# Output path of the gated FFN block: the residual sum moves out of `x2` into separate buffers, stored per token tile with one semaphore per tile

A Trainium2 kernel in raw Bass, reviewed for correctness before it was run.

## The reference

~~~python
import numpy as np
import jax
import jax.numpy as jnp
def _softmax(x, axis=-1):
    return jax.nn.softmax(x, axis=axis)
def _gelu(x):
    return jax.nn.gelu(x, approximate=True)
def _silu(x):
    return jax.nn.silu(x)
def _sigmoid(x):
    return jax.nn.sigmoid(x)
def _layernorm(x, axis=-1, eps=1e-05):
    m = jnp.mean(x, axis=axis, keepdims=True)
    v = jnp.var(x, axis=axis, keepdims=True)
    return (x - m) / jnp.sqrt(v + eps)
def _scatter_add(tgt, idx, src, axis=0):
    return tgt.at[idx].add(src)
def _segment_sum(src, seg, n):
    return jax.ops.segment_sum(src, seg, n)
kernel_name = 'mk_flamingo_gated_d1_seqx_r4_fe795e'
def setup_inputs(seed: int=0):
    np.random.seed(seed)
    _w = jnp.asarray
    def _rec_inputs():
        import jax
        import jax.numpy as jnp
        _rk = jax.random.key(seed)
        x = -0.0003929 + 0.9999 * jax.random.normal(jax.random.fold_in(_rk, 1), (8, 256, 512), jnp.float32)
        _lenS = 256 - jax.random.randint(jax.random.fold_in(_rk, 7), (8,), 0, max(1, 256 // 4) + 1, jnp.int32)
        _lenS2 = 256 - jax.random.randint(jax.random.fold_in(_rk, 8), (8,), 0, max(1, 256 // 4) + 1, jnp.int32)
        _ctx_2048P = jax.random.normal(jax.random.fold_in(_rk, 11), (8, 16, 512), jnp.float32)
        _ctx_2048c = jax.random.dirichlet(jax.random.fold_in(_rk, 511), 0.3 * jnp.ones((16,), jnp.float32), (8, 256))
        _ctx_2048t = jnp.einsum('bsk,bkd->bsd', _ctx_2048c, _ctx_2048P)
        _ctx_2048t = _ctx_2048t * jax.lax.rsqrt(jnp.mean(jnp.square(_ctx_2048t)) + 1e-12) * 0.953939
        ctx_2048 = -0.000514642 + 1.00011 * (_ctx_2048t + 0.3 * jax.random.normal(jax.random.fold_in(_rk, 611), (8, 256, 512), jnp.float32))
        _validS = jnp.arange(256)[None, :] < _lenS[:, None]
        _validS2 = jnp.arange(256)[None, :] < _lenS2[:, None]
        _causal = jnp.tril(jnp.ones((256, 256), dtype=bool))
        mask_BxSxS2_ff0 = jnp.where(jnp.ones((8, 256, 256), dtype=bool), 0.0, -1000000000.0).astype(jnp.float32)
        _g = jax.random.normal(jax.random.fold_in(_rk, 9001), (2, 1), jnp.float32)
        _g = jnp.sign(_g) * jnp.maximum(jnp.abs(_g), 1.0) + (_g == 0) * 1.0
        g_xattn = _g[0]
        g_ffn = _g[1]
        return (x, ctx_2048, mask_BxSxS2_ff0, g_xattn, g_ffn)
    x, ctx_2048, mask_BxSxS2_ff0, g_xattn, g_ffn = _rec_inputs()
    def _L0_xattn_setup():
        import jax, jax.numpy as jnp
        import numpy as np
        NUM_HEADS = 16
        EPS = 1e-08
        def _dyn_quant(x):
            s = jnp.maximum(jnp.max(jnp.abs(x), axis=-1, keepdims=True) / 127.0, EPS)
            q = jnp.clip(jnp.round(x / s), -127.0, 127.0)
            return (q, s)
        def _quant_weight(w):
            s = jnp.maximum(jnp.max(jnp.abs(w), axis=1, keepdims=True) / 127.0, EPS)
            q = jnp.clip(jnp.round(w / s), -127.0, 127.0)
            return (q, s)
        def _w8a8_linear(x, w, b):
            qx, sx = _dyn_quant(x)
            qw, sw = _quant_weight(w)
            y = jnp.einsum('bnc,oc->bno', qx, qw) * (sx * sw[:, 0])
            return y + b
        key = jax.random.key(seed)
        ks = jax.random.split(key, 9)
        B, N, L, C = (2, 1024, 128, 512)
        sc = 0.02
        return {'x': jax.random.normal(ks[0], (B, N, C), jnp.float32), 'cond': jax.random.normal(ks[1], (B, L, C), jnp.float32), 'mask': jnp.zeros((B, N, L), jnp.float32), 'wq': jax.random.normal(ks[2], (C, C), jnp.float32) * sc, 'bq': jnp.zeros((C,), jnp.float32), 'wk': jax.random.normal(ks[3], (C, C), jnp.float32) * sc, 'bk': jnp.zeros((C,), jnp.float32), 'wv': jax.random.normal(ks[4], (C, C), jnp.float32) * sc, 'bv': jnp.zeros((C,), jnp.float32), 'wo': jax.random.normal(ks[5], (C, C), jnp.float32) * sc, 'bo': jnp.zeros((C,), jnp.float32)}
    _L0_xattn_all = _L0_xattn_setup()
    _L0_xattn_in = {k: v for k, v in _L0_xattn_all.items() if k in ('wq', 'bq', 'wk', 'bk', 'wv', 'bv', 'wo', 'bo')}
    del _L0_xattn_all
    def _L0_ffn_setup():
        import jax, jax.numpy as jnp
        import numpy as np
        FP8_MAX = 448.0
        GLOBAL_DIV = 448.0 * 6.0
        def _fp8(x):
            return x.astype(jnp.float8_e4m3fn).astype(jnp.float32)
        def _reorder_quantize_x(x, idx):
            scale = jnp.max(jnp.abs(x)) / GLOBAL_DIV
            xr = (x / scale)[:, idx]
            scale_x = jnp.max(jnp.abs(xr), axis=1, keepdims=True) / FP8_MAX
            qx = _fp8(xr / scale_x)
            return (qx, scale_x, scale)
        def _qlinear(qx, scale_x, scale, W, idx, out_idx=None):
            Wr = W[:, idx]
            w_scale = jnp.max(jnp.abs(Wr), axis=1, keepdims=True) / FP8_MAX
            qw = _fp8(Wr / w_scale)
            y = qx * scale_x @ (qw * w_scale).T * scale
            if out_idx is not None:
                y = y[:, out_idx]
            return y
        key = jax.random.key(seed)
        ks = jax.random.split(key, 6)
        B, S, H, I = (2, 256, 512, 1408)
        return {'x': jax.random.normal(ks[0], (B, S, H), jnp.float32), 'w_gate': jax.random.normal(ks[1], (I, H), jnp.float32) * 0.02, 'w_up': jax.random.normal(ks[2], (I, H), jnp.float32) * 0.02, 'w_down': jax.random.normal(ks[3], (H, I), jnp.float32) * 0.02, 'up_reorder_index': jax.random.permutation(ks[4], jnp.arange(H, dtype=jnp.int64)), 'down_reorder_index': jax.random.permutation(ks[5], jnp.arange(I, dtype=jnp.int64))}
    _L0_ffn_all = _L0_ffn_setup()
    _L0_ffn_in = {k: v for k, v in _L0_ffn_all.items() if k in ('w_gate', 'w_up', 'w_down', 'up_reorder_index', 'down_reorder_index')}
    del _L0_ffn_all
    return {'x': x, 'ctx_2048': ctx_2048, 'mask_BxSxS2_ff0': mask_BxSxS2_ff0, 'g_xattn': g_xattn, 'g_ffn': g_ffn, 'L0_xattn_wq': _L0_xattn_in['wq'], 'L0_xattn_bq': _L0_xattn_in['bq'], 'L0_xattn_wk': _L0_xattn_in['wk'], 'L0_xattn_bk': _L0_xattn_in['bk'], 'L0_xattn_wv': _L0_xattn_in['wv'], 'L0_xattn_bv': _L0_xattn_in['bv'], 'L0_xattn_wo': _L0_xattn_in['wo'], 'L0_xattn_bo': _L0_xattn_in['bo'], 'L0_ffn_w_gate': _L0_ffn_in['w_gate'], 'L0_ffn_w_up': _L0_ffn_in['w_up'], 'L0_ffn_w_down': _L0_ffn_in['w_down'], 'L0_ffn_up_reorder_index': _L0_ffn_in['up_reorder_index'], 'L0_ffn_down_reorder_index': _L0_ffn_in['down_reorder_index']}
def reference(x, ctx_2048, mask_BxSxS2_ff0, g_xattn, g_ffn, L0_xattn_wq, L0_xattn_bq, L0_xattn_wk, L0_xattn_bk, L0_xattn_wv, L0_xattn_bv, L0_xattn_wo, L0_xattn_bo, L0_ffn_w_gate, L0_ffn_w_up, L0_ffn_w_down, L0_ffn_up_reorder_index, L0_ffn_down_reorder_index):
    import jax
    import jax.numpy as jnp
    def _L0_xattn_ref(x, cond, mask, wq, bq, wk, bk, wv, bv, wo, bo):
        import jax, jax.numpy as jnp
        import numpy as np
        NUM_HEADS = 16
        EPS = 1e-08
        def _dyn_quant(x):
            s = jnp.maximum(jnp.max(jnp.abs(x), axis=-1, keepdims=True) / 127.0, EPS)
            q = jnp.clip(jnp.round(x / s), -127.0, 127.0)
            return (q, s)
        def _quant_weight(w):
            s = jnp.maximum(jnp.max(jnp.abs(w), axis=1, keepdims=True) / 127.0, EPS)
            q = jnp.clip(jnp.round(w / s), -127.0, 127.0)
            return (q, s)
        def _w8a8_linear(x, w, b):
            qx, sx = _dyn_quant(x)
            qw, sw = _quant_weight(w)
            y = jnp.einsum('bnc,oc->bno', qx, qw) * (sx * sw[:, 0])
            return y + b
        B, N, C = x.shape
        L = cond.shape[1]
        H = NUM_HEADS
        D = C // H
        inv_sqrt_d = np.float32(1.0 / np.sqrt(D))
        q = _w8a8_linear(x, wq, bq).reshape(B, N, H, D).transpose(0, 2, 1, 3)
        k = (cond @ wk.T + bk).reshape(B, L, H, D).transpose(0, 2, 1, 3)
        v = (cond @ wv.T + bv).reshape(B, L, H, D).transpose(0, 2, 1, 3)
        scores = jnp.einsum('bhnd,bhld->bhnl', q, k) * inv_sqrt_d + mask[:, None]
        attn = jax.nn.softmax(scores, axis=-1)
        o = jnp.einsum('bhnl,bhld->bhnd', attn, v)
        o = o.transpose(0, 2, 1, 3).reshape(B, N, C)
        return _w8a8_linear(o, wo, bo)
    def _L0_ffn_ref(x, w_gate, w_up, w_down, up_reorder_index, down_reorder_index):
        import jax, jax.numpy as jnp
        import numpy as np
        FP8_MAX = 448.0
        GLOBAL_DIV = 448.0 * 6.0
        def _fp8(x):
            return x.astype(jnp.float8_e4m3fn).astype(jnp.float32)
        def _reorder_quantize_x(x, idx):
            scale = jnp.max(jnp.abs(x)) / GLOBAL_DIV
            xr = (x / scale)[:, idx]
            scale_x = jnp.max(jnp.abs(xr), axis=1, keepdims=True) / FP8_MAX
            qx = _fp8(xr / scale_x)
            return (qx, scale_x, scale)
        def _qlinear(qx, scale_x, scale, W, idx, out_idx=None):
            Wr = W[:, idx]
            w_scale = jnp.max(jnp.abs(Wr), axis=1, keepdims=True) / FP8_MAX
            qw = _fp8(Wr / w_scale)
            y = qx * scale_x @ (qw * w_scale).T * scale
            if out_idx is not None:
                y = y[:, out_idx]
            return y
        B, S, H = x.shape
        xf = x.reshape(B * S, H)
        qx, sx, sc = _reorder_quantize_x(xf, up_reorder_index)
        g = _qlinear(qx, sx, sc, w_gate, up_reorder_index, out_idx=down_reorder_index)
        u = _qlinear(qx, sx, sc, w_up, up_reorder_index, out_idx=down_reorder_index)
        t = jax.nn.silu(g) * u
        qt, st, sct = _reorder_quantize_x(t, down_reorder_index)
        y = _qlinear(qt, st, sct, w_down, down_reorder_index)
        return y.reshape(B, S, H)
    x = x + jnp.tanh(g_xattn[0]) * _L0_xattn_ref(_layernorm(x, axis=-1), ctx_2048, mask_BxSxS2_ff0, L0_xattn_wq, L0_xattn_bq, L0_xattn_wk, L0_xattn_bk, L0_xattn_wv, L0_xattn_bv, L0_xattn_wo, L0_xattn_bo)
    x = x + jnp.tanh(g_ffn[0]) * _L0_ffn_ref(_layernorm(x, axis=-1), L0_ffn_w_gate, L0_ffn_w_up, L0_ffn_w_down, L0_ffn_up_reorder_index, L0_ffn_down_reorder_index)
    return x
_drawn_inputs = setup_inputs
def setup_inputs(seed=0):
    import zlib
    import numpy as np
    out = dict(_drawn_inputs(seed))
    spreads = {'L0_xattn_bq': (0.0, 0.8),
     'L0_xattn_bk': (0.0, 2.0),
     'L0_xattn_bv': (0.0, 0.1),
     'L0_xattn_bo': (0.0, 0.1)}
    factors = {'L0_xattn_wq': 8.0, 'L0_xattn_wk': 8.0}
    for name, (base, spread) in spreads.items():
        noise = np.random.default_rng([zlib.crc32(name.encode()), seed]).standard_normal(out[name].shape)
        drawn = base * np.exp(spread * noise) if base else spread * noise
        out[name] = jnp.asarray(drawn.astype(out[name].dtype))
    for name, factor in factors.items():
        out[name] = (out[name] * factor).astype(out[name].dtype)
    return out
~~~

## The kernel before

This version passed the check below.

Parts that the change does not touch are left out, as marked.

~~~python
from collections import namedtuple
from contextlib import ExitStack
import concourse.bass as bass
from concourse import mybir
F32 = mybir.dt.float32
BF16 = mybir.dt.bfloat16
FP16 = mybir.dt.float16
ALU = mybir.AluOpType
ACT = mybir.ActivationFunctionType
AX = mybir.AxisListType
P = 128
ROUND = 1.5 * 2.0**23
TWO20 = 2.0**20
M_LEAST = 2.0**14 * (1 + 2.0**-5)
EPS_Q = 1e-8
EPS_LN = 1e-5
SLOTS = 16
LEAD = 12
SpBlocks = namedtuple('SpBlocks', """out_store x_load ctx_load mask_load x_turn o_turn x2_turn t_turn""")
PoolBlocks = namedtuple('PoolBlocks', """load x_var x2_add x2_var x_plus_bias up_scale gate_up out_add""")
ActBlocks = namedtuple('ActBlocks', """pro_round_q unit_mag_0 gate_tanhs pro_round_o wo_scaled oqT_high k_out_1 x_int o_int tT_high up_copy t_mag_0 t_mag_1
t_mag_2 head_exp head_probT group_oT o_round k_out_0 x_centre x_round x2_mag_0 x2_mag_1 q_high gate_tanh unit_copy
# ... lines 23 to 29 left out
q_scale_0 t_scales y2_scale""")
def need(eng, sem, count):
    if isinstance(count, int) and count <= 0:
        return
    eng.wait_ge(sem, count)
def need_alone(eng, passed, *waits):
    counts = [n if isinstance(n, int) else eng.to_reg(n) for _, n in waits]
    eng.wait_ge(*passed)
    for (sem, _), n in zip(waits, counts):
        need(eng, sem, n)
def build(nc, x, ctx_in, mask, g_xattn, g_ffn, wq, bq, wk, bk, wv, bv, wo, bo,
          w_gate, w_up, w_down, up_index, down_index, out):
    NB, N, C = x.shape
    L = ctx_in.shape[2]
    I = w_gate.shape[0]
    H = 16
    Dh = C // H
    NT = N // P
    CC = C // P
    IC = I // P
    LC = L // P
    HG = H // 4
    ISD = float(Dh) ** -0.5
    assert (NT, CC, LC, Dh, HG, SLOTS) == (2, 4, 2, 32, 4, H) and N == L == 256 and IC * P == I
    CHUNKS = [(0, 512), (512, 512), (1024, I - 1024)]
    NCH = len(CHUNKS)
    W_UNITS = IC + CC
    JOBS = NT + NT * NCH
    assert JOBS % 2 == 0
    with ExitStack() as stack:
        def sb(name, shape, dt=F32):
            return stack.enter_context(nc.sbuf_tensor(name, shape, dt))
        def sem(name):
            return stack.enter_context(nc.semaphore(name))
# ... lines 64 to 129 left out
        th = sb("th", [P, 512])
        t_sb = sb("t_sb", [P, NT, I])
        ts_ = sb("ts", [P, 5, NT])
        mag = sb("mag", [P, 2, 512])
        unit_h = sb("unit_h", [P, 2, I], BF16)
        q8 = sb("q8", [P, NT * I], BF16)
        centred_first = q8[:, 0:2 * NT * C].bitcast(F32).rearrange("p (t c) -> p t c", t=NT)
        ints_x = raw_o[:, 2, :].bitcast(BF16).rearrange("p (t c) -> p t c", t=NT)
        ints_o = raw_o[:, 3, :].bitcast(BF16).rearrange("p (t c) -> p t c", t=NT)
        oqT = turned[:, CC * N:2 * CC * N].rearrange("p (c n) -> p c n", c=CC)
        prob_late = q8_last[:, 0:4 * NT * L].bitcast(F32).rearrange("p (h t l) -> p h t l", h=2, t=NT)
        prob_of = [prob[:, 0], prob[:, 1], prob_late[:, 0], prob_late[:, 1]]
        tT_of = [unit_h[:, t, :].rearrange("p (c n) -> p c n", c=IC) for t in range(NT)]
        neg_mean = xs[:, 5, :]
        ve2, rstd2 = var2[:, 0, :], var2[:, 1, :]
        xT = turned[:, 0:CC * N].rearrange("p (c n) -> p c n", c=CC)
        wgT, wuT = wguT[:, 0], wguT[:, 1]
        wg_scale, wu_scale = wgu_scale[:, 0, :], wgu_scale[:, 1, :]
        bank = [stack.enter_context(nc.psum_tensor(f"bank_{n}", [P, 512], F32))
                for n in ("h0", "h1", "h2", "h3", "o", "a", "g", "u")]
        HEAD_BANK, O_BANK, A_BANK, G_BANK, U_BANK = bank[0:4], bank[4], bank[5], bank[6], bank[7]
        V_BANK = (A_BANK, O_BANK)
# ... lines 152 to 154 left out
        FFN = ((x2, gate, up, th, (t_sb[:, 0, :], t_sb[:, 1, :]), q8, mag, x2T, turned, xT, None, stats2, mv2, ve2, rstd2,
# ... lines 156 to 165 left out
        wf_loaded_2 wf_loaded_3 first_loaded_0 first_loaded_1 index_loaded
        consts_zero consts pow_const bias_ready tanh_ready w8_scaled w8_rounded w8_ints pro_turned pro_out
        wo_bc wo_scale_ready wf_scaled wf_mag wf_lifted wf_sum wf_ready wf_turned wf_out
        x_stats x_moments x_neg_mean x_var x_centred x_plus_ready x_scaled x_rounded x_ints xT_ready sx_ps
        sx_ready k_ps k_ready q_ps q_scaled q_ready v_ps v_ready
        o_ints oqT_ready_0 oqT_ready_1 x2T_ready_0 x2T_ready_1 tT_low_0 tT_low_1 tT_high_0 tT_high_1
        scored masked exped turned_ps turned_out pv_done oT_ready sums_inv
        o_ps o_normed o_scaled o_rounded oqT_ps oq_out_dve oq_out_act y_ps y_scaled x2_ready x2_stats x2_moments x2_var
        x2_centred x2_scaled mag_ready sum_ready q8_ready x2T_ps x2T_ready g_ps u_ps g_ready u_ready tanh_done
        u_scaled gu_ready t_ready t_scaled tT_ps tT_out_dve tT_out_act d_ps y2_ready out_ready stored""".split()
        s = {n: sem(n) for n in names}
        s_last = {n: sem(n + "_last") for n in names[names.index("oqT_ps"):names.index("stored")]}
        block = stack.enter_context(nc.Block())
        def k_bank(W, hf):
            return A_BANK if hf == 0 else O_BANK if W else G_BANK
        PRO = [("q", 0), ("q", 1), ("o", 0), ("o", 1)]
        def pieces(name):
            return [e for e in range(len(PRO)) if PRO[e][0] == name]
        def pro_bank(e):
            return HEAD_BANK[e]
        raw8 = {"q": kf[:, :, :, :].rearrange("p a c n -> p (a c n)"),
# ... lines 187 to 195 left out
        PAIRS = [("pair", c) for c in range(IC)]
        UNITS = [("down", 0), ("down", 1)] + PAIRS[0:2] + [("down", 2), ("down", 3)] + PAIRS[2:]
        DVE_UNITS = (7, 9, 11, 13)
# ... lines 199 to 211 left out
        def unit_loaded(k):
            if k < 2:
                return s[f"first_loaded_{k}"], 16
            return s[f"wf_loaded_{k % 4}"], sum(32 if UNITS[j][0] == "pair" else 16 for j in range(k % 4, k + 1, 4) if j >= 2)
        def unit_at(u, first):
            k = (u - first) // 2 + 1
            return [k] if (u - first) % 2 == 0 and 0 <= k < W_UNITS and u >= 0 else []
# ... lines 219 to 229 left out
        def _(sp):
# ... lines 231 to 235 left out
            load_weight("q", wq)
            sp.dma_start(x_in[:, :, :], x[bass.ds(0, 1)].rearrange("o (t p) c -> p (o t) c", p=P)).then_inc(s["x_loaded"], 16)
            load_weight("k", wk)
            sp.dma_start(c_in[:, :, :], ctx_in[bass.ds(0, 1)].rearrange("o (c p) l -> p (o c) l", p=P)).then_inc(s["ctx_loaded"], 16)
            load_weight("v", wv)
            load_weight("o", wo)
            sp.dma_start(bo_row[:, :], bo.rearrange("(a n) -> a n", a=1).to_broadcast([P, C])).then_inc(s["row_loaded"], 16)
            sp.dma_start(bv_row[:, :], bv.rearrange("(a n) -> a n", a=1).to_broadcast([P, C])).then_inc(s["row_loaded"], 16)
            sp.wait_ge(s["wq_loaded"], 16)
            sp.dma_start(mask_sb[:, 0, :, :], mask[bass.ds(0, 1)].rearrange("o (t p) l -> p (o t) l", p=P)).then_inc(s["mask_loaded_0"], 16)
            def blocks(b):
                B2 = b - 2
                def x_load(slot):
                    if b + 1 < NB:
                        sp.wait_ge(s["x_plus_ready"], b + 1)
                        sp.wait_ge(s["x_centred"], b + 1)
                        sp.dma_start(x_in[:, :, :], x[bass.ds(b + 1, 1)].rearrange("o (t p) c -> p (o t) c", p=P)).then_inc(s["x_loaded"], 16)
                def ctx_load(slot):
                    if b + 1 < NB:
                        sp.wait_ge(s["v_ps"], 2 * (b + 1))
                        sp.dma_start(c_in[:, :, :], ctx_in[bass.ds(b + 1, 1)].rearrange("o (c p) l -> p (o c) l", p=P)).then_inc(s["ctx_loaded"], 16)
                def mask_load(slot):
                    if b + 1 < NB:
                        par = (b + 1) % 2
                        need(sp, s["masked"], 16 * b)
                        sp.dma_start(mask_sb[:, par, :, :], mask[bass.ds(b + 1, 1)].rearrange("o (t p) l -> p (o t) l", p=P)).then_inc(s[f"mask_loaded_{par}"], 16)
                def out_store(slot):
                    if b > 2:
                        sp.wait_ge(s["out_ready"], 1 + 2 * (b - 2))
                        sp.dma_start(out[bass.ds(b - 3, 1)].rearrange("o (t p) c -> p (o t) c", p=P), x2[:, :, :]).then_inc(s["stored"], 16)
                def x_turn(slot):
                    t = slot
                    need(sp, s["q_ps"], 2 * b)
                    sp.wait_ge(s["x_ints"], 2 * b + t + 1)
                    sp.dma_start_transpose(xT[:, :, t * P:(t + 1) * P], x_ints(b)[:, t, :]).then_inc(s["xT_ready"], 16)
                def o_turn(slot):
                    t = slot
                    need(sp, s["y_ps"], 2 * (B2 - 1) + t + 1 if B2 else 0)
                    sp.wait_ge(s["o_ints"], 2 * B2 + t + 1)
                    sp.dma_start_transpose(oqT[:, :, t * P:(t + 1) * P], ints_o[:, t, :]).then_inc(s[f"oqT_ready_{t}"], 16)
                def x2_turn(slot):
                    t = slot
                    if B2:
# ... lines 279 to 281 left out
                    sp.dma_start_transpose(x2T[:, :, t * P:(t + 1) * P], xq[:, t, :]).then_inc(s[f"x2T_ready_{t}"], 16)
                def t_turn(slot):
                    t, k = slot // NCH, slot % NCH
                    off, w = CHUNKS[k]
                    need(sp, s["d_ps"], 2 * B2 + t if B2 else 0)
                    sp.wait_ge(s["q8_ready"], JOBS * B2 + NT + NCH * t + k + 1)
                    sp.dma_start_transpose(tT_of[t][:, off // P:(off + w) // P, :], q8[:, t * I + off:t * I + off + w]).then_inc(
                        s[f"tT_low_{t}" if k < 2 else f"tT_high_{t}"], 16)
                return SpBlocks(out_store, x_load, ctx_load, mask_load, x_turn, o_turn, x2_turn, t_turn)
            def first_step_order(k):
                k.x_turn(0); k.x_turn(1); k.x_load(0); k.mask_load(0); k.ctx_load(0)
            def second_step_order(k):
                k.x_load(0); k.x_turn(0); k.x_turn(1); k.ctx_load(0); k.mask_load(0)
            def steady_step_order(k):
                k.o_turn(0); k.o_turn(1); k.out_store(0); k.x_turn(0); k.x_turn(1); k.x2_turn(0); k.x2_turn(1); k.x_load(0); k.t_turn(0)
                k.t_turn(1); k.t_turn(2); k.ctx_load(0); k.t_turn(3); k.t_turn(4); k.t_turn(5); k.mask_load(0)
            def tail_order(k):
                k.o_turn(0); k.o_turn(1); k.out_store(0); k.x2_turn(0); k.x2_turn(1); k.t_turn(2); k.t_turn(0); k.t_turn(1); k.t_turn(3)
                k.t_turn(4); k.t_turn(5)
            first_step_order(blocks(0))
            second_step_order(blocks(1))
            for b in range(2, NB):
                steady_step_order(blocks(b))
            tail_order(blocks(NB))
            sp.wait_ge(s["out_ready"], 1 + 2 * (NB - 1))
            sp.dma_start(out[bass.ds(NB - 2, 1)].rearrange("o (t p) c -> p (o t) c", p=P), x2[:, :, :]).then_inc(s["stored"], 16)
            sp.wait_ge(s_last["out_ready"], 1 + 2)
            sp.dma_start(out[bass.ds(NB - 1, 1)].rearrange("o (t p) c -> p (o t) c", p=P), x_in[:, :, :]).then_inc(s["stored"], 16)
            sp.wait_ge(s["stored"], 16 * NB)
        @block.gpsimd
        def _(pool):
            def load_unit(k):
                kind, n = UNITS[k]
                if kind == "down":
                    pool.dma_start(unit_raw(k), w_down[n * P:(n + 1) * P, :]).then_inc(unit_loaded(k)[0], 16)
                else:
                    for m, src in enumerate((w_gate, w_up)):
                        pool.indirect_dma_start(unit_raw(k)[:, m * C:(m + 1) * C], None, src,
                                                bass.IndirectOffsetOnAxis(ap=index[:, n:n + 1], axis=0)).then_inc(unit_loaded(k)[0], 16)
            for name in ("out_ready",):
                pool.sem_inc(s[name], 1)
# ... lines 323 to 339 left out
            def blocks(b, par, A, OLD, D, W):
# ... lines 341 to 346 left out
                    if 4 <= k < W_UNITS:
                        pool.wait_ge(s["wf_ready"], k - 3)
                        load_unit(k)
                def x_var(slot):
                    need_alone(pool, (s["pow_const"], 1), (s["x_moments"], b + 1))
                    pool.tensor_scalar(ve[:, :], mv[:, :, 1], EPS_LN, None, ALU.add).then_inc(s["x_var"], 1)
                    pool.wait_ge(s["x_var"], 2 * b + 1)
                    pool.tensor_tensor(rstd[:, :], ve[:, :], neg_half[:, :], ALU.pow).then_inc(s["x_var"], 1)
                def x2_add(slot):
                    need(pool, s["stored"], 16 * B2)
                    for t in range(NT):
                        pool.wait_ge(f["y_scaled"], 2 * B2 + t + 1)
                        pool.tensor_tensor(x2[:, t, :], rows[:, t, :], x_plus[:, par, t, :], ALU.add).then_inc(f["x2_ready"], 1)
                def x2_var(slot):
                    need_alone(pool, (s["pow_const"], 1), (f["x2_moments"], d - 1))
                    pool.tensor_scalar(ve2[:, :], mv2[:, :, 1], EPS_LN, None, ALU.add).then_inc(f["x2_var"], 1)
                    pool.wait_ge(f["x2_var"], 2 * B2 + 1)
                    pool.tensor_tensor(rstd2[:, :], ve2[:, :], neg_half[:, :], ALU.pow).then_inc(f["x2_var"], 1)
                def x_plus_bias(slot):
# ... lines 366 to 372 left out
                def up_scale(slot):
                    c = slot - 6
                    off, w = CHUNKS[c % NCH]
                    pool.wait_ge(f["u_ready"], 1 + 6 * B2 + c + 1)
                    pool.tensor_tensor(up[:, c % 2, 0:w], up[:, c % 2, 0:w], wu_scale[:, off:off + w], ALU.mult).then_inc(f["u_scaled"], 1)
                def gate_up(slot):
                    c = slot - 6
                    w = CHUNKS[c % NCH][1]
                    if OLD:
                        pool.wait_ge(f["u_scaled"], 6 * B2 + c + 1)
                    else:
                        pool.wait_ge(f["u_ready"], 1 + 6 * B2 + c + 1)
                    pool.wait_ge(f["g_ready"], 1 + 6 * B2 + c + 1)
                    pool.tensor_tensor(up[:, c % 2, 0:w], gate[:, c % 2, 0:w], up[:, c % 2, 0:w], ALU.mult).then_inc(f["gu_ready"], 1)
                def out_add(slot):
                    t = (slot - 13) // 2
                    pool.wait_ge(f["y2_ready"], 1 + 2 * B2 + t + 1)
                    pool.tensor_tensor(x2[:, t, :], x2[:, t, :], y2[:, :], ALU.add).then_inc(f["out_ready"], 1)
                return PoolBlocks(
                    load, x_var, x2_add, x2_var, x_plus_bias, up_scale, gate_up, out_add)
            def first_step_order(k):
                k.load(6); k.x_var(0); k.load(4); k.load(8); k.load(10); k.x_plus_bias(4); k.load(14); k.load(12)
            def second_step_order(k):
                k.load(2); k.x_plus_bias(4); k.load(0); k.load(4); k.x_var(0); k.load(8); k.load(6)
            def steady_step_order(k):
                k.x_var(0); k.x2_add(1); k.x_plus_bias(4); k.x2_var(2); k.up_scale(6); k.gate_up(6); k.up_scale(7)
                k.gate_up(7); k.up_scale(8); k.gate_up(8); k.up_scale(9); k.gate_up(9); k.up_scale(10); k.up_scale(11)
# ... lines 400 to 411 left out
        def _(act):
            act.dma_start(index[:, :], down_index.rearrange("(c p) -> p c", p=P), allow_slow_non_contiguous=True).then_inc(s["index_loaded"], 16)
            for name in ("tT_out_act", "u_ready"):
                act.sem_inc(s[name], 1)
# ... lines 416 to 449 left out
            def blocks(b, par, A, NEW, OLD, D, W):
# ... lines 451 to 456 left out
                def mag_t(t, k):
                    act.wait_ge(f["t_scaled"], 8 * B2 + 4 * t + 4)
                    off, w = CHUNKS[k]
                    J = NT + NCH * t + k
                    need(act, f["q8_ready"], JOBS * B2 + J - 1)
                    act.activation(mag[:, J % 2, 0:w], t_sb[t][:, off:off + w], ACT.Abs, scale=ts_[:, 4, t:t + 1])
                    act.activation(t_sb[t][:, off:off + w], t_sb[t][:, off:off + w], ACT.Copy,
                                   scale=ts_[:, 3, t:t + 1]).then_inc(f["mag_ready"], 1)
                def mag_x2(t):
                    act.wait_ge(f["x2_scaled"], 5 * B2 + 5)
# ... lines 467 to 492 left out
                def oqT_high(slot):
                    act.wait_ge(f["oqT_ps"], d - 1)
                    if not OLD:
                        act.wait_ge(s["q_ps"], 2 * NB)
                    act.wait_ge(f["d_ps"], 1 + 2 * B2)
                    act.activation(turned[:, 2 * N:4 * N], U_BANK[:, :], ACT.Identity, bias=-ROUND).then_inc(f["oq_out_act"], 1)
                def k_out_1(slot):
                    k_out(1)
                def x_int(slot):
                    for t in range(NT):
                        act.wait_ge(s["x_rounded"], 2 * b + t + 1)
                        act.activation(x_ints(b)[:, t, :], centred(b)[:, t, :], ACT.Identity, bias=-ROUND).then_inc(s["x_ints"], 1)
                def o_int(slot):
                    for t in range(NT):
                        act.wait_ge(s["o_rounded"], 2 * (b - 2) + t + 1)
                        act.activation(ints_o[:, t, :], rows[:, t, :], ACT.Identity, bias=-ROUND).then_inc(s["o_ints"], 1)
                def tT_high(slot):
                    t = (slot - 12) // 2
                    act.wait_ge(f["tT_ps"], 1 + 2 * B2 + t + 1)
                    if t == 0:
                        act.wait_ge(s["q_ps"], at_most(2 * (b + 1), 2 * NB))
                    else:
                        act.wait_ge(f["d_ps"], 1 + 2 * B2 + 1)
                    act.activation(turned[:, 8 * P:IC * P], half(U_BANK)[:, 0:(IC - 8) * P], ACT.Copy).then_inc(f["tT_out_act"], 1)
                def up_copy(slot):
                    c = slot - 6
                    t, w = c // NCH, CHUNKS[c % NCH][1]
                    act.wait_ge(f["u_ps"], 1 + 6 * B2 + c + 1)
                    act.wait_ge(f["t_ready"], 1 + 6 * B2 + max(c - 1, 0))
                    act.activation(up[:, c % 2, 0:w], U_BANK[:, 0:w], ACT.Copy, scale=x2s[:, 5, t:t + 1]).then_inc(f["u_ready"], 1)
                def t_mag_0(slot):
# ... lines 524 to 580 left out
                def gate_tanh(slot):
                    c = slot - 6
                    w = CHUNKS[c % NCH][1]
                    act.wait_ge(f["g_ready"], 1 + 6 * B2 + c + 1)
                    act.wait_ge(f["t_ready"], 1 + 6 * B2 + c)
                    act.activation(th[:, 0:w], gate[:, c % 2, 0:w], ACT.Tanh, scale=0.5).then_inc(f["tanh_done"], 1)
                def unit_copy(slot):
# ... lines 588 to 644 left out
        def _(pe):
# ... lines 646 to 658 left out
            def turn_unit(k):
# ... lines 660 to 668 left out
                ins.then_inc(s["wf_turned"], 1)
            def blocks(b, par, A, NEW, OLD, D, W):
                d, f = (2, s_last) if b == NB + 1 else (b, s)
                B2 = d - 2
# ... lines 673 to 734 left out
                def oqT_turn(slot):
                    pe.wait_ge(s["o_rounded"], 2 * NB)
                    pe.wait_ge(s["masked"], 16 * NB)
                    for c in range(CC):
                        for t in range(NT):
                            ins = pe.transpose((G_BANK, U_BANK)[c // 2][:, (c % 2) * N + t * P:(c % 2) * N + (t + 1) * P],
                                               rows[:, t, c * P:(c + 1) * P], ident[:, :])
                    ins.then_inc(f["oqT_ps"], 1)
                def group_pv(slot):
                    g = slot // 4
# ... lines 745 to 888 left out
                def down_project_high(slot):
# ... lines 890 to 892 left out
                    else:
                        pe.wait_ge(f["tT_out_act"], 1 + t + 1)
                    for c in range(8, IC):
                        ins = pe.matmul(G_BANK[:, :], (tT_of[t] if f is s else tT)[:, c, :], wdT[:, c, :], start=False, stop=(c == IC - 1))
                    ins.then_inc(f["d_ps"], 1)
                return PeBlocks(
                    pro_turn_q, pro_turn_o, wo_scale_turn, head_score, head_turn, oqT_turn,
# ... lines 900 to 947 left out
        def _(dve):
# ... lines 949 to 952 left out
            def scale8(name, n):
                dve.wait_ge(s[f"w{name}_loaded"], 16)
                dve.tensor_reduce(w8_max[:, n, :], raw8[name], AX.X, ALU.max, apply_absolute_value=True).then_inc(s["w8_scaled"], 1)
                dve.wait_ge(s["w8_scaled"], 3 * n + 1)
                dve.tensor_scalar(w8_s[:, n, :], w8_max[:, n, :], 1.0 / 127.0, EPS_Q, ALU.mult, ALU.max).then_inc(s["w8_scaled"], 1)
                dve.wait_ge(s["w8_scaled"], 3 * n + 2)
                dve.reciprocal(w8_r[:, n, :], w8_s[:, n, :]).then_inc(s["w8_scaled"], 1)
# ... lines 960 to 973 left out
            def scale_unit(k):
# ... lines 975 to 979 left out
                dve.wait_ge(s["wf_scaled"], k0 + 1)
                dve.tensor_scalar(wf_s[:, b2, 0, 0:n], wf_max[:, b2, 0:n], 1.0 / 448.0, None, ALU.mult).then_inc(s["wf_scaled"], 1)
                dve.tensor_scalar(wf_s[:, b2, 1, 0:n], wf_max[:, b2, 0:n], 1.0 / 448.0 / TWO20, None, ALU.mult).then_inc(s["wf_scaled"], 1)
                dve.wait_ge(s["wf_scaled"], k0 + 3)
                dve.reciprocal(wf_r[:, b2, :, 0:n], wf_s[:, b2, :, 0:n]).then_inc(s["wf_scaled"], 1)
            def sums_before(k):
                return sum(len(unit_parts(j)) for j in range(k))
            def round_unit(k):
                raw, dst, parts = unit_raw(k), unit_q(k), unit_parts(k)
                dve.wait_ge(s["wf_mag"], k + 1)
                if k in DVE_UNITS:
                    for n in range(2):
                        dve.tensor_scalar(raw[:, n * C:(n + 1) * C], raw[:, n * C:(n + 1) * C], wf_r[:, k % 3, 0, n:n + 1], None,
                                          ALU.mult).then_inc(s["wf_lifted"], 1)
                    dve.wait_ge(s["wf_lifted"], 2 * DVE_UNITS.index(k) + 2)
                for lo_, hi_, m in parts:
                    dve.scalar_tensor_tensor(raw[:, lo_:hi_], m[:, 0:hi_ - lo_], M_LEAST, raw[:, lo_:hi_], ALU.max, ALU.add).then_inc(s["wf_sum"], 1)
                need(dve, s["wf_turned"], k - 1)
                for n, (lo_, hi_, m) in enumerate(parts):
# ... lines 999 to 1001 left out
            def sum_fp8(f, J, m, v, dst, w):
                dve.wait_ge(f["mag_ready"], J + 1)
                dve.scalar_tensor_tensor(v, m[:, 0:w], M_LEAST, v, ALU.max, ALU.add).then_inc(f["sum_ready"], 1)
            def sub_fp8(f, J, m, v, dst, w):
                dve.wait_ge(f["sum_ready"], J + 1)
                need(dve, f["q8_ready"], J)
                dve.scalar_tensor_tensor(dst, m[:, 0:w], M_LEAST, v, ALU.max, ALU.subtract).then_inc(f["q8_ready"], 1)
            def blocks(b, par, A, NEW, OLD, D, W):
# ... lines 1010 to 1027 left out
                def v_out(lt):
                    dve.wait_ge(s["v_ps"], 2 * b + lt + 1)
                    if lt == 0:
                        need(dve, s["pv_done"], 4 * (b - 1))
                    dve.tensor_tensor(v_sb[:, par, lt, :], V_BANK[lt][:, :], bv_row[:, :], ALU.add).then_inc(s["v_ready"], 1)
                def t_chunk(c):
                    t, (off, w) = c // NCH, CHUNKS[c % NCH]
                    dve.wait_ge(f["tanh_done"], 6 * B2 + c + 1)
                    dve.wait_ge(f["gu_ready"], 6 * B2 + c + 1)
                    if c == 0:
                        dve.wait_ge(f["q8_ready"], JOBS * B2)
                    dve.scalar_tensor_tensor(t_sb[t][:, off:off + w], th[:, 0:w], 1.0, up[:, c % 2, 0:w], ALU.add,
                                             ALU.mult).then_inc(f["t_ready"], 1)
                def t_job(t, k):
                    J, (off, w) = NT + NCH * t + k, CHUNKS[k]
# ... lines 1043 to 1061 left out
                def x_stats(slot):
# ... lines 1063 to 1070 left out
                    dve.wait_ge(s["x_moments"], b + 1)
                    dve.tensor_scalar(neg_mean[:, :], mv[:, :, 0], -1.0, None, ALU.mult).then_inc(s["x_neg_mean"], 1)
                def oqT_low(slot):
                    dve.wait_ge(f["oqT_ps"], d - 1)
                    if not OLD:
                        dve.wait_ge(s["q_ps"], 2 * NB)
                    dve.wait_ge(f["d_ps"], 1 + 2 * B2)
                    dve.tensor_scalar(turned[:, 0:2 * N], G_BANK[:, :], ROUND, None, ALU.subtract).then_inc(f["oq_out_dve"], 1)
                def head_mask(slot):
                    n = 16 * b + slot - LEAD
# ... lines 1081 to 1100 left out
                def tT_low(slot):
                    t = (slot - 12) // 2
                    dve.wait_ge(f["tT_ps"], 1 + 2 * B2 + t + 1)
                    if t == 0:
                        dve.wait_ge(s["q_ps"], at_most(2 * (b + 1), 2 * NB))
                    else:
                        dve.wait_ge(f["d_ps"], 1 + 2 * B2 + 1)
                    dve.tensor_copy(turned[:, 0:8 * P], half(G_BANK)).then_inc(f["tT_out_dve"], 1)
                def v_evac(slot):
                    v_out(slot - 11)
                def o_norm(slot):
# ... lines 1112 to 1117 left out
                    dve.tensor_tensor(rows[:, t, :].rearrange("p (h d) -> p h d", h=H),
                                      (A_BANK, U_BANK if A and not W else O_BANK)[t][:, :].rearrange("p (h d) -> p h d", h=H),
                                      rinv[:, t * H:(t + 1) * H].unsqueeze(2).to_broadcast([P, H, Dh]), ALU.mult).then_inc(s["o_normed"], 1)
                def o_max(slot):
                    t = slot - 14
                    dve.wait_ge(s["o_normed"], 2 * (b - 1) + t + 1)
                    dve.tensor_reduce(os_[:, 0, t:t + 1], rows[:, t, :], AX.X, ALU.max, apply_absolute_value=True).then_inc(s["o_scaled"], 1)
                def o_scales(slot):
                    dve.wait_ge(s["o_scaled"], 4 * b - 2)
                    dve.tensor_scalar(os_[:, 1, :], os_[:, 0, :], 1.0 / 127.0, EPS_Q, ALU.mult, ALU.max).then_inc(s["o_scaled"], 1)
                    dve.wait_ge(s["o_scaled"], 4 * b - 1)
                    dve.reciprocal(os_[:, 2, :], os_[:, 1, :]).then_inc(s["o_scaled"], 1)
                def gate_scale(slot):
                    c = slot - 6
                    t, (off, w) = c // NCH, CHUNKS[c % NCH]
                    dve.wait_ge(f["g_ps"], 6 * B2 + c + 1)
                    dve.wait_ge(f["t_ready"], 1 + 6 * B2 + max(c - 1, 0))
                    dve.scalar_tensor_tensor(gate[:, c % 2, 0:w], G_BANK[:, 0:w], x2s[:, 5, t:t + 1], wg_scale[:, off:off + w],
                                             ALU.mult, ALU.mult).then_inc(f["g_ready"], 1)
                    if not OLD:
                        dve.wait_ge(f["u_ps"], 1 + 6 * B2 + c + 1)
                        dve.scalar_tensor_tensor(up[:, c % 2, 0:w], U_BANK[:, 0:w], x2s[:, 5, t:t + 1], wu_scale[:, off:off + w],
                                                 ALU.mult, ALU.mult).then_inc(f["u_ready"], 1)
                def unit_round(slot):
                    for k in W and rounded_unit(SLOTS * b + slot) or []:
# ... lines 1143 to 1150 left out
                def y_scale(slot):
                    for t, bk_ in enumerate((U_BANK, G_BANK)):
                        dve.wait_ge(f["y_ps"], 2 * B2 + t + 1)
                        dve.scalar_tensor_tensor(rows[:, t, :], bk_[:, :], os_[:, 1, t:t + 1], wo_scale[:, :], ALU.mult,
                                                 ALU.mult).then_inc(f["y_scaled"], 1)
                    if not OLD:
                        dve.wait_ge(s["x_plus_ready"], NB)
                        dve.wait_ge(s["x_centred"], NB)
                        for t in range(NT):
                            dve.wait_ge(f["y_scaled"], 2 * B2 + t + 1)
                            dve.tensor_tensor(x2[:, t, :], rows[:, t, :], x_plus[:, par, t, :], ALU.add).then_inc(f["x2_ready"], 1)
                def x_scales(slot):
                    dve.wait_ge(s["x_centred"], b + 1)
                    dve.wait_ge(s["x_var"], 2 * b + 2)
                    dve.tensor_reduce(xs[:, 0, :], centred(b), AX.X, ALU.max, apply_absolute_value=True).then_inc(s["x_scaled"], 1)
                    dve.wait_ge(s["x_scaled"], 5 * b + 1)
                    dve.tensor_tensor(xs[:, 1, :], xs[:, 0, :], rstd[:, :], ALU.mult).then_inc(s["x_scaled"], 1)
                    dve.wait_ge(s["x_scaled"], 5 * b + 2)
                    dve.tensor_scalar(xs[:, 2, :], xs[:, 1, :], 1.0 / 127.0, EPS_Q, ALU.mult, ALU.max).then_inc(s["x_scaled"], 1)
                    dve.wait_ge(s["x_scaled"], 5 * b + 3)
                    need(dve, s["sx_ps"], b)
                    dve.reciprocal(xs[:, 3, :], xs[:, 2, :])
                    dve.tensor_scalar(xs[:, 1, :], xs[:, 2, :], ISD, None, ALU.mult).then_inc(s["x_scaled"], 1)
                    dve.wait_ge(s["x_scaled"], 5 * b + 4)
                    dve.tensor_tensor(xs[:, 4, :], xs[:, 3, :], rstd[:, :], ALU.mult).then_inc(s["x_scaled"], 1)
                def x2_stats(slot):
                    dve.wait_ge(f["x2_ready"], 2 * (d - 1))
# ... lines 1178 to 1189 left out
                def x2_max(slot):
                    dve.wait_ge(f["x2_centred"], d - 1)
                    dve.tensor_reduce(x2s[:, 0, :], rows[:, :, :], AX.X, ALU.max, apply_absolute_value=True).then_inc(f["x2_scaled"], 1)
                    dve.wait_ge(f["x2_scaled"], 5 * B2 + 1)
                    dve.tensor_scalar(x2s[:, 1, :], x2s[:, 0, :], 1.0 / 448.0, None, ALU.mult).then_inc(f["x2_scaled"], 1)
                    dve.tensor_scalar(x2s[:, 2, :], x2s[:, 0, :], 1.0 / 448.0 / TWO20, None, ALU.mult).then_inc(f["x2_scaled"], 1)
                    dve.wait_ge(f["x2_scaled"], 5 * B2 + 3)
                    dve.reciprocal(x2s[:, 3:5, :], x2s[:, 1:3, :]).then_inc(f["x2_scaled"], 1)
                    dve.wait_ge(f["x2_var"], 2 * (d - 1))
                    dve.tensor_tensor(x2s[:, 5, :], x2s[:, 1, :], rstd2[:, :], ALU.mult).then_inc(f["x2_scaled"], 1)
                def bias_scale(slot):
                    dve.wait_ge(s["small_loaded"], 64)
                    dve.tensor_scalar(bq_col[:, :], bq_col[:, :], ISD, None, ALU.mult).then_inc(s["bias_ready"], 1)
                    dve.wait_ge(s["row_loaded"], 32)
                    dve.wait_ge(s["tanh_ready"], 1)
                    dve.tensor_scalar(bo_row[:, :], bo_row[:, :], tgate[:, 0:1], None, ALU.mult).then_inc(s["bias_ready"], 1)
                def x2_sum_0(slot):
                    sum_fp8(f, *x2_job(0))
# ... lines 1208 to 1229 left out
                def t_scales(slot):
                    t = (slot - 9) // 2
                    dve.wait_ge(f["t_ready"], 1 + 6 * B2 + NCH * (t + 1))
                    k0 = 8 * B2 + 4 * t
                    dve.tensor_reduce(ts_[:, 0, t:t + 1], t_sb[t], AX.X, ALU.max, apply_absolute_value=True).then_inc(f["t_scaled"], 1)
                    dve.wait_ge(f["t_scaled"], k0 + 1)
                    dve.tensor_scalar(ts_[:, 1, t:t + 1], ts_[:, 0, t:t + 1], 1.0 / 448.0, None, ALU.mult).then_inc(f["t_scaled"], 1)
                    dve.tensor_scalar(ts_[:, 2, t:t + 1], ts_[:, 0, t:t + 1], 1.0 / 448.0 / TWO20, None, ALU.mult).then_inc(f["t_scaled"], 1)
                    dve.wait_ge(f["t_scaled"], k0 + 3)
                    dve.reciprocal(ts_[:, 3:5, t:t + 1], ts_[:, 1:3, t:t + 1]).then_inc(f["t_scaled"], 1)
                def y2_scale(slot):
                    t = (slot - 13) // 2
                    dve.wait_ge(f["d_ps"], 1 + 2 * B2 + t + 1)
                    dve.wait_ge(f["out_ready"], 1 + 2 * B2 + t)
                    if t == 0 and not OLD:
                        dve.wait_ge(s["out_ready"], 1 + 2 * (NB - 1))
                    dve.scalar_tensor_tensor(y2[:, :], G_BANK[:, :], ts_[:, 1, t:t + 1], wd_scale[:, :], ALU.mult,
                                             ALU.mult).then_inc(f["y2_ready"], 1)
                    if not OLD:
                        dve.wait_ge(f["y2_ready"], 1 + 2 * B2 + t + 1)
                        dve.tensor_tensor(x2[:, t, :], x2[:, t, :], y2[:, :], ALU.add).then_inc(f["out_ready"], 1)
                return DveBlocks(
                    unit_scale_0, pro_scale_q, pro_int_q, unit_round_0, pro_q, pro_scale_o, pro_int_o,
                    pro_o, x_stats, oqT_low, head_mask, x2T_copy, sx_copy, tT_low, v_evac, o_norm, o_max,
                    o_scales, gate_scale, unit_round, unit_scale, q_scale_1, t_mul, y_scale, x_scales, x2_stats,
                    x2_centre, x2_max, bias_scale, x2_sum_0, x2_sub_0, x2_sum_1, x2_sub_1, t_sum_0, t_sum_1, t_sub_0,
                    t_sub_1, t_sum_2, t_sub_2, t_mul_last, q_scale_0, t_scales, y2_scale)
            def first_step_order(k):
                k.unit_scale_0(0); k.unit_scale(0); k.unit_round_0(0); k.unit_round(3); k.pro_scale_q(0)
                k.unit_scale(2); k.x_stats(0); k.unit_scale(4); k.unit_round(5); k.pro_int_q(0); k.pro_scale_o(2)
# ... lines 1260 to 1304 left out
_INS = ['x', 'ctx_2048', 'mask_BxSxS2_ff0', 'g_xattn', 'g_ffn', 'L0_xattn_wq', 'L0_xattn_bq', 'L0_xattn_wk', 'L0_xattn_bk',
        'L0_xattn_wv', 'L0_xattn_bv', 'L0_xattn_wo', 'L0_xattn_bo', 'L0_ffn_w_gate', 'L0_ffn_w_up', 'L0_ffn_w_down',
        'L0_ffn_up_reorder_index', 'L0_ffn_down_reorder_index']
_TURNED = ('ctx_2048', 'L0_xattn_wk', 'L0_xattn_wv')
_OUTS = [((8, 256, 512), 'float32')]
def kernel(**inputs):
# ... lines 1311 to 1316 left out
    for name in _INS:
# ... lines 1318 to 1322 left out
        args.append(nc.dram_tensor(f"in_{name}_dram", a.shape, _mybir.dt.from_np(a.dtype), kind="ExternalInput").ap())
    for i, (shape, dtype) in enumerate(_OUTS):
        dt = _mybir.dt.from_np(_np.dtype(dtype))
        args.append(nc.dram_tensor(f"out_{i}_dram", shape, dt, kind="ExternalOutput").ap())
# ... lines 1327 to 1331 left out
~~~

## The change

The final sum `x2 + y2` is written over the scaled down projection, in a buffer chosen by `y2_of`, instead of back into `x2`. The next batch's `x2_add` then no longer waits for an output DMA. Each 128-token tile is stored by its own DMA, counted on `stored_0` or `stored_1`. The second tile borrows `raw_o[:, 2, :]`, and the last two batches borrow from dead halves of `x_plus`.

~~~diff
--- before.py
+++ after.py
@@ -135,8 +135,12 @@
         q8 = sb("q8", [P, NT * I], BF16)
         centred_first = q8[:, 0:2 * NT * C].bitcast(F32).rearrange("p (t c) -> p t c", t=NT)
         ints_x = raw_o[:, 2, :].bitcast(BF16).rearrange("p (t c) -> p t c", t=NT)
         ints_o = raw_o[:, 3, :].bitcast(BF16).rearrange("p (t c) -> p t c", t=NT)
+        def y2_of(d, t):
+            if d == NB + 1:
+                return x_plus[:, 1, t, :]
+            return y2[:, :] if t == 0 else x_plus[:, 0, 0, :] if d == NB else raw_o[:, 2, :]
         oqT = turned[:, CC * N:2 * CC * N].rearrange("p (c n) -> p c n", c=CC)
         prob_late = q8_last[:, 0:4 * NT * L].bitcast(F32).rearrange("p (h t l) -> p h t l", h=2, t=NT)
         prob_of = [prob[:, 0], prob[:, 1], prob_late[:, 0], prob_late[:, 1]]
         tT_of = [unit_h[:, t, :].rearrange("p (c n) -> p c n", c=IC) for t in range(NT)]
@@ -171,11 +175,11 @@
         o_ints oqT_ready_0 oqT_ready_1 x2T_ready_0 x2T_ready_1 tT_low_0 tT_low_1 tT_high_0 tT_high_1
         scored masked exped turned_ps turned_out pv_done oT_ready sums_inv
         o_ps o_normed o_scaled o_rounded oqT_ps oq_out_dve oq_out_act y_ps y_scaled x2_ready x2_stats x2_moments x2_var
         x2_centred x2_scaled mag_ready sum_ready q8_ready x2T_ps x2T_ready g_ps u_ps g_ready u_ready tanh_done
-        u_scaled gu_ready t_ready t_scaled tT_ps tT_out_dve tT_out_act d_ps y2_ready out_ready stored""".split()
+        u_scaled gu_ready t_ready t_scaled tT_ps tT_out_dve tT_out_act d_ps y2_ready out_ready stored_0 stored_1""".split()
         s = {n: sem(n) for n in names}
-        s_last = {n: sem(n + "_last") for n in names[names.index("oqT_ps"):names.index("stored")]}
+        s_last = {n: sem(n + "_last") for n in names[names.index("oqT_ps"):names.index("stored_0")]}
         block = stack.enter_context(nc.Block())
         def k_bank(W, hf):
             return A_BANK if hf == 0 else O_BANK if W else G_BANK
         PRO = [("q", 0), ("q", 1), ("o", 0), ("o", 1)]
@@ -259,11 +263,13 @@
                         par = (b + 1) % 2
                         need(sp, s["masked"], 16 * b)
                         sp.dma_start(mask_sb[:, par, :, :], mask[bass.ds(b + 1, 1)].rearrange("o (t p) l -> p (o t) l", p=P)).then_inc(s[f"mask_loaded_{par}"], 16)
                 def out_store(slot):
+                    t = slot
                     if b > 2:
-                        sp.wait_ge(s["out_ready"], 1 + 2 * (b - 2))
-                        sp.dma_start(out[bass.ds(b - 3, 1)].rearrange("o (t p) c -> p (o t) c", p=P), x2[:, :, :]).then_inc(s["stored"], 16)
+                        sp.wait_ge(s["out_ready"], 1 + 2 * (b - 3) + t + 1)
+                        sp.dma_start(out[bass.ds(b - 3, 1)][:, t * P:(t + 1) * P, :].rearrange("o p c -> p (o c)"),
+                                     y2_of(b - 1, t)).then_inc(s[f"stored_{t}"], 16)
                 def x_turn(slot):
                     t = slot
                     need(sp, s["q_ps"], 2 * b)
                     sp.wait_ge(s["x_ints"], 2 * b + t + 1)
@@ -292,23 +298,25 @@
                 k.x_turn(0); k.x_turn(1); k.x_load(0); k.mask_load(0); k.ctx_load(0)
             def second_step_order(k):
                 k.x_load(0); k.x_turn(0); k.x_turn(1); k.ctx_load(0); k.mask_load(0)
             def steady_step_order(k):
-                k.o_turn(0); k.o_turn(1); k.out_store(0); k.x_turn(0); k.x_turn(1); k.x2_turn(0); k.x2_turn(1); k.x_load(0); k.t_turn(0)
+                k.o_turn(0); k.o_turn(1); k.out_store(1); k.out_store(0); k.x_turn(0); k.x_turn(1); k.x2_turn(0); k.x2_turn(1); k.x_load(0); k.t_turn(0)
                 k.t_turn(1); k.t_turn(2); k.ctx_load(0); k.t_turn(3); k.t_turn(4); k.t_turn(5); k.mask_load(0)
             def tail_order(k):
-                k.o_turn(0); k.o_turn(1); k.out_store(0); k.x2_turn(0); k.x2_turn(1); k.t_turn(2); k.t_turn(0); k.t_turn(1); k.t_turn(3)
+                k.o_turn(0); k.o_turn(1); k.out_store(1); k.out_store(0); k.x2_turn(0); k.x2_turn(1); k.t_turn(2); k.t_turn(0); k.t_turn(1); k.t_turn(3)
                 k.t_turn(4); k.t_turn(5)
             first_step_order(blocks(0))
             second_step_order(blocks(1))
             for b in range(2, NB):
                 steady_step_order(blocks(b))
             tail_order(blocks(NB))
-            sp.wait_ge(s["out_ready"], 1 + 2 * (NB - 1))
-            sp.dma_start(out[bass.ds(NB - 2, 1)].rearrange("o (t p) c -> p (o t) c", p=P), x2[:, :, :]).then_inc(s["stored"], 16)
-            sp.wait_ge(s_last["out_ready"], 1 + 2)
-            sp.dma_start(out[bass.ds(NB - 1, 1)].rearrange("o (t p) c -> p (o t) c", p=P), x_in[:, :, :]).then_inc(s["stored"], 16)
-            sp.wait_ge(s["stored"], 16 * NB)
+            for b, done, first in ((NB, s["out_ready"], 1 + 2 * (NB - 2)), (NB + 1, s_last["out_ready"], 1)):
+                for t in range(NT):
+                    sp.wait_ge(done, first + t + 1)
+                    sp.dma_start(out[bass.ds(b - 2, 1)][:, t * P:(t + 1) * P, :].rearrange("o p c -> p (o c)"),
+                                 y2_of(b, t)).then_inc(s[f"stored_{t}"], 16)
+            for t in range(NT):
+                sp.wait_ge(s[f"stored_{t}"], 16 * NB)
         @block.gpsimd
         def _(pool):
             def load_unit(k):
                 kind, n = UNITS[k]
@@ -352,9 +360,8 @@
                     pool.tensor_scalar(ve[:, :], mv[:, :, 1], EPS_LN, None, ALU.add).then_inc(s["x_var"], 1)
                     pool.wait_ge(s["x_var"], 2 * b + 1)
                     pool.tensor_tensor(rstd[:, :], ve[:, :], neg_half[:, :], ALU.pow).then_inc(s["x_var"], 1)
                 def x2_add(slot):
-                    need(pool, s["stored"], 16 * B2)
                     for t in range(NT):
                         pool.wait_ge(f["y_scaled"], 2 * B2 + t + 1)
                         pool.tensor_tensor(x2[:, t, :], rows[:, t, :], x_plus[:, par, t, :], ALU.add).then_inc(f["x2_ready"], 1)
                 def x2_var(slot):
@@ -386,9 +393,9 @@
                     pool.tensor_tensor(up[:, c % 2, 0:w], gate[:, c % 2, 0:w], up[:, c % 2, 0:w], ALU.mult).then_inc(f["gu_ready"], 1)
                 def out_add(slot):
                     t = (slot - 13) // 2
                     pool.wait_ge(f["y2_ready"], 1 + 2 * B2 + t + 1)
-                    pool.tensor_tensor(x2[:, t, :], x2[:, t, :], y2[:, :], ALU.add).then_inc(f["out_ready"], 1)
+                    pool.tensor_tensor(y2_of(b, t), x2[:, t, :], y2_of(b, t), ALU.add).then_inc(f["out_ready"], 1)
                 return PoolBlocks(
                     load, x_var, x2_add, x2_var, x_plus_bias, up_scale, gate_up, out_add)
             def first_step_order(k):
                 k.load(6); k.x_var(0); k.load(4); k.load(8); k.load(10); k.x_plus_bias(4); k.load(14); k.load(12)
@@ -498,8 +505,9 @@
                     act.activation(turned[:, 2 * N:4 * N], U_BANK[:, :], ACT.Identity, bias=-ROUND).then_inc(f["oq_out_act"], 1)
                 def k_out_1(slot):
                     k_out(1)
                 def x_int(slot):
+                    need(act, s["stored_1"], 16 * (b - 2))
                     for t in range(NT):
                         act.wait_ge(s["x_rounded"], 2 * b + t + 1)
                         act.activation(x_ints(b)[:, t, :], centred(b)[:, t, :], ACT.Identity, bias=-ROUND).then_inc(s["x_ints"], 1)
                 def o_int(slot):
@@ -1129,8 +1137,10 @@
                     dve.reciprocal(os_[:, 2, :], os_[:, 1, :]).then_inc(s["o_scaled"], 1)
                 def gate_scale(slot):
                     c = slot - 6
                     t, (off, w) = c // NCH, CHUNKS[c % NCH]
+                    if not OLD and c == 0:
+                        dve.wait_ge(s["stored_1"], 16 * (NB - 2))
                     dve.wait_ge(f["g_ps"], 6 * B2 + c + 1)
                     dve.wait_ge(f["t_ready"], 1 + 6 * B2 + max(c - 1, 0))
                     dve.scalar_tensor_tensor(gate[:, c % 2, 0:w], G_BANK[:, 0:w], x2s[:, 5, t:t + 1], wg_scale[:, off:off + w],
                                              ALU.mult, ALU.mult).then_inc(f["g_ready"], 1)
@@ -1239,16 +1249,15 @@
                     dve.reciprocal(ts_[:, 3:5, t:t + 1], ts_[:, 1:3, t:t + 1]).then_inc(f["t_scaled"], 1)
                 def y2_scale(slot):
                     t = (slot - 13) // 2
                     dve.wait_ge(f["d_ps"], 1 + 2 * B2 + t + 1)
-                    dve.wait_ge(f["out_ready"], 1 + 2 * B2 + t)
-                    if t == 0 and not OLD:
-                        dve.wait_ge(s["out_ready"], 1 + 2 * (NB - 1))
-                    dve.scalar_tensor_tensor(y2[:, :], G_BANK[:, :], ts_[:, 1, t:t + 1], wd_scale[:, :], ALU.mult,
+                    if OLD and not (b == NB and t):
+                        need(dve, s[f"stored_{t}"], 16 * B2)
+                    dve.scalar_tensor_tensor(y2_of(b, t), G_BANK[:, :], ts_[:, 1, t:t + 1], wd_scale[:, :], ALU.mult,
                                              ALU.mult).then_inc(f["y2_ready"], 1)
                     if not OLD:
                         dve.wait_ge(f["y2_ready"], 1 + 2 * B2 + t + 1)
-                        dve.tensor_tensor(x2[:, t, :], x2[:, t, :], y2[:, :], ALU.add).then_inc(f["out_ready"], 1)
+                        dve.tensor_tensor(y2_of(b, t), x2[:, t, :], y2_of(b, t), ALU.add).then_inc(f["out_ready"], 1)
                 return DveBlocks(
                     unit_scale_0, pro_scale_q, pro_int_q, unit_round_0, pro_q, pro_scale_o, pro_int_o,
                     pro_o, x_stats, oqT_low, head_mask, x2T_copy, sx_copy, tT_low, v_evac, o_norm, o_max,
                     o_scales, gate_scale, unit_round, unit_scale, q_scale_1, t_mul, y_scale, x_scales, x2_stats,
~~~

## The check

The check is the build for the chip, then a run in the instruction-level simulator with its race detector on. The run must end, and the outputs must be finite and agree with the reference within bounds. The ways it can end:

A. it passes
B. a data race: two accesses to the same memory (SBUF, PSUM or DRAM) that nothing orders, a PSUM bank conflict among them
C. a semaphore race: a wait that different increments can meet, or an increment or clear that is not ordered with a wait and can change what the wait sees
D. deadlock or hang: instructions wait on each other for ever, whether the build finds the cycle, the simulator stops, or the run times out
E. NaN or inf turns up in an output or on the way
F. wrong values: finite, but they differ from the reference by more than the check allows
G. a read of memory that was never written or still holds another tile's data, or an access out of bounds
H. the build refuses the kernel: no space, an operand or instruction that the hardware rules do not allow, or a check of the builder such as low-precision accumulation
I. the chip stops the program with an error

## The review, before the run

**`y2` (tile 0).** DVE writes it, Pool adds into it and SP stores it.
- Pool waits on `y2_ready`. SP waits for `out_ready` at `1 + 2*(b-3) + t + 1`, which is exactly the increment of step b-1.
- The next overwrite waits `stored_0 >= 16*B2`. At step b that is b-2 stores, batches 0 to b-3. This is safe, including at b = NB.

**`raw_o[:, 2, :]` (tile 1, steps 2 to NB-1).** It shares bytes with `ints_x`.
- In step b, ACT fills it, SP transposes it into `xT`, and PE consumes `xT` for q. DVE writes it only after `d_ps` for t = 1.
- The q projection feeds the heads that start at slot 12, so the transposes should be done before the slot-14 down projection. The PE order list is not shown.
- The next `x_int` waits `stored_1 >= 16*(b-2)`. At b = 3 that is 16, the store of batch 0. The count is right.

**`x_plus`.**
- Step NB puts tile 1 in `x_plus[:, 0, 0, :]`. Pool's `x2_add` read that parity earlier, and DVE observed `x2_ready` before its FFN work.
- The last chain uses `x_plus[:, 1, t, :]`, which DVE itself read in `y_scale`. It also waited `x_plus_ready >= NB`.
- A hidden alias of `x_plus` in the last FFN buffer set would break this. Nothing shown suggests one.

**`x2`.** `x2_add` lost its store wait, but no DMA reads `x2` now.
- Its last reader is `out_add`, earlier on the same Pool queue and on the same partitions. `mag_t` already has a same-engine read-then-overwrite on ACT with no wait.
- DVE's readers precede the `y_scaled` that `x2_add` waits for.

**Deadlock.** `x_int(b)` now needs SP to reach `out_store(1)`, which stands behind `o_turn(0); o_turn(1)`.
- Those need ACT's `o_int(b)`, so `o_int` must precede `x_int` in ACT's list, which is not shown.
- The o data is ready at the start of a step, the x chain is longer, and SP takes o before x. The order is very likely right.
- `out_add(b-1)` and `y2_scale(b-1)` depend only on step b-1.

**Last `out_ready`.** The old total was `1 + 2`; the new waits are 2 and 3. DVE no longer waits for the initial increment itself. If Pool issues that increment, Pool's later signals to DVE order it. `u_ready` already mixes an initial increment with DVE increments in the same way.

**Least trusted: `stored_1` in the tail.** With NB = 8, `gate_scale` of the last chain waits `stored_1 >= 96`, for batches 0 to 5.
- `if OLD and not (b == NB and t)` removes the only wait that would surely place store 5 before store 6.
- If the tail list runs `y2_scale(15)` of step 8 before the last chain's first `gate_scale`, store 6 can be in flight before that wait. The 96 could then be met by a mixture.
- The Trainium skill's "DMA: Bandwidth & Descriptors" page warns that two DMAs in flight on one semaphore make a count ambiguous, and that one issuing queue does not complete in order.
- If `gate_scale` comes first in DVE's list, or Pool's `out_add(15)` comes after the last chain's `gate_up`, the count is exact. The separate bank, buffer and semaphore sets show that the two chains interleave, but the list is hidden.

In steady state the count is exact: `y2_scale(b, 1)` waits for `16*B2` before the next store can exist. The closing `16*NB` waits need every increment.

**Shapes.** `out[...][:, t*P:(t+1)*P, :].rearrange("o p c -> p (o c)")` gives [128, 512], matching the SBUF views. It merges a size-1 dim whose stride is not 512, so it needs a rearrange that ignores unit dims. `names.index("stored_0")` keeps the same `s_last` set.

**Numerics.** The operands and the order of the sum are unchanged.

Chances: A 0.50, B 0.11, C 0.22, D 0.06, E 0.01, F 0.02, G 0.02, H 0.05, I 0.01.
Forecast: A

## The result

The version failed with a data race.

~~~text
RaceCondition: Single-core race (core 0)
WRITE(x2) without proper synchronization with prior op READ(x2) which is Pool instruction #178, but this WRITE is only synchronized with Pool instructions through #177.
Prior Instruction I-830 :  PL TensorTensor wait:S[y2_ready]>=12 out=[dt.float32@y2_set:[[512, 128], [1, 512]]] in=[dt.float32@x2_set:[[1024, 128], [1, 512]], dt.float32@y2_set:[[512, 128], [1, 512]]] op=AluOpType.add  update:S[out_ready]++1
Current Instruction I-834 :  PL TensorTensor wait:S[y_scaled]>=13 out=[dt.float32@x2_set:[[1024, 128], [1, 512]]] in=[dt.float32@rows_set:[[1024, 128], [1, 512]], dt.float32@x_plus_set:[[2048, 128], [1, 512]]] op=AluOpType.add  update:S[x2_ready]++1
~~~

## The repair

A later version passed the same check. Against the failing version:

~~~diff
--- before.py
+++ after.py
@@ -355,18 +355,20 @@
                     if 4 <= k < W_UNITS:
                         pool.wait_ge(s["wf_ready"], k - 3)
                         load_unit(k)
                 def x_var(slot):
                     need_alone(pool, (s["pow_const"], 1), (s["x_moments"], b + 1))
                     pool.tensor_scalar(ve[:, :], mv[:, :, 1], EPS_LN, None, ALU.add).then_inc(s["x_var"], 1)
                     pool.wait_ge(s["x_var"], 2 * b + 1)
                     pool.tensor_tensor(rstd[:, :], ve[:, :], neg_half[:, :], ALU.pow).then_inc(s["x_var"], 1)
                 def x2_add(slot):
+                    if B2:
+                        pool.wait_ge(s["out_ready"], 1 + 2 * B2)
                     for t in range(NT):
                         pool.wait_ge(f["y_scaled"], 2 * B2 + t + 1)
                         pool.tensor_tensor(x2[:, t, :], rows[:, t, :], x_plus[:, par, t, :], ALU.add).then_inc(f["x2_ready"], 1)
                 def x2_var(slot):
                     need_alone(pool, (s["pow_const"], 1), (f["x2_moments"], d - 1))
                     pool.tensor_scalar(ve2[:, :], mv2[:, :, 1], EPS_LN, None, ALU.add).then_inc(f["x2_var"], 1)
                     pool.wait_ge(f["x2_var"], 2 * B2 + 1)
                     pool.tensor_tensor(rstd2[:, :], ve2[:, :], neg_half[:, :], ALU.pow).then_inc(f["x2_var"], 1)
                 def x_plus_bias(slot):
~~~

## Why

**Which trips.** The current instruction waits for `y_scaled` at 13. In `x2_add` the wait is `2 * B2 + t + 1`, so B2 = 6, t = 0, step b = 8 = NB. The prior instruction waits for `y2_ready` at 12. In `out_add` the wait is `1 + 2 * B2 + t + 1`, so B2 = 5, t = 0, step 7. Both run on Pool and touch tile 0 of `x2`: `out_add` of step 7 reads it, and `x2_add` of step 8 overwrites it with the next batch's residual.

**What ordered them before.** Two waits did.
- Pool itself executed `need(pool, s["stored"], 16 * B2)`. Each store was issued only after SP had seen `out_ready` for both tiles, so the wait proved that both reads had finished.
- DVE, in `y2_scale` for t = 1, executed `dve.wait_ge(f["out_ready"], 1 + 2 * B2 + t)`. At step 7 that is 12, the increment of `out_add` tile 0. The later `y_scaled` carried this knowledge back to Pool.

**What the change removed.** Both. The `stored` wait looked unnecessary because no DMA reads `x2` any more. The `out_ready` wait looked unnecessary because the two tiles no longer share `y2`. Each also carried write-after-read order on `x2` (DVE's wait at this step for tile 0 alone), and that hazard still exists: `out_add` now writes elsewhere but still reads `x2[:, t, :]`.

**What is left.** At step 8, `x2_add` waits only for `y_scaled`.
- The newest Pool result that DVE is shown to wait for in step 7 is `gu_ready` in `t_chunk`, at 6·5 + 6 = 36. That comes from the last `gate_up`.
- DVE's replacement waits in step 7 are `need(dve, s[f"stored_{t}"], 16 * B2)`, that is 80. They reach no further than the stores of step 6's results.

This fits "only synchronized with Pool instructions through #177" if that last `gate_up` directly precedes `out_add`. The end of Pool's order list is cut, so the match is likely, not proved.

**Why step 8 and not step 3.** The message does not say. The code offers a candidate. In steps 3 to 7 Pool's `steady_step_order` runs `x_var(0)` before `x2_add(1)`. There Pool waits for its own increment, `pool.wait_ge(s["x_var"], 2 * b + 1)`, from an instruction issued after the previous step's `out_add` instructions. If the detector takes that completion to cover earlier Pool instructions, as "through #177" suggests, the pair is ordered in those steps. Step 8 has no x chain: `x_var` there would need `x_moments` at 9, and there are eight batches. Pool's list for step 8 is left out, so this is likely, not proved.

**The repair.** The two lines are `if B2:` and `pool.wait_ge(s["out_ready"], 1 + 2 * B2)`. At B2 = 6 the count is 13: the initial increment plus two from each of steps 2 to 7. No later `out_add` can have run, because Pool itself is waiting, so 13 means that every earlier `out_add` read of both tiles has completed.

This supplies the missing order rather than hiding it, and it does so without the output DMA. The wait cannot hang on its own successors, since the `out_add` instructions it counts stand earlier in Pool's program. It covers every trip with B2 ≥ 1, so it does not depend on a path through the x chain.

The repair changes nothing in `y2_of`, the borrowed parts of `raw_o` and `x_plus`, the split `stored_0` and `stored_1`, `gate_scale` or SP's stores. All of these passed unchanged in the later version.

## On a chip

Probably only the checker objects, though nothing was run on a chip. Both instructions cover the same 128 partitions, and the Trainium skill's GPSIMD Engine Reference says a core owns 16 partitions and begins the next instruction once its own share of the previous one is done, so the core that overwrites a part of `x2` should be the one that has already read it. That is an inference from the page, which measures a read of another core's writes and not this write-after-read.

## The review in hindsight

The review looked at the exact pair and closed it wrongly: "Its last reader is `out_add`, earlier on the same Pool queue and on the same partitions. `mag_t` already has a same-engine read-then-overwrite on ACT with no wait."

It took program order on Pool as enough for the check, and its precedent came from another engine. The runs show that ACT's pair was accepted and Pool's was refused; the output does not say why the two are treated differently. The two pairs also differ in form: in `mag_t` the activation that overwrites `t_sb` reads it too, while `x2_add` does not read `x2`, and that was reason not to carry the precedent across.

The code could have shown it. The diff deletes both waits that tied the next `x2_add` to `out_add`: `need(pool, s["stored"], 16 * B2)` and `dve.wait_ge(f["out_ready"], 1 + 2 * B2 + t)`. Counting step 8 with B2 = 6 leaves `y_scaled >= 13` as the only wait, and in the DVE code shown, no remaining wait before it names step 7's `out_ready` or a store of step 7's result. The review named `out_add` as the last reader but did not look for a wait that orders it before the overwrite.

The place it trusted least, `stored_1` in the tail, was not the fault: those lines stand unchanged in the version that passed. B received 0.11.

## What to carry to other kernels

Before deleting a wait, list every order it carries, including those it proves through another engine, not only the hazard it seems to have been written for. When a result moves out of a buffer, the old buffer may still be read, so check which wait orders its next overwrite after that reader, directly or through another engine. Do not take one accepted same-engine pair as proof for a pair of another form. Count the last trip separately, because chains that supply order in the steady steps may be absent there.
